# A change to a kernel

A Trainium2 kernel in raw Bass. Each change is traced through the code before it is run; then its result is given, and at the end why.

## The inputs

From the reference program:

~~~python
kernel_name = 'mk_conv_preact_d2_conv_nhwc256_r4_9e721c'
~~~

The reference program's inputs, by name, type and shape:

~~~text
x: float32 [8, 32, 32, 64]
L0_conv_wg: float32 [3, 3, 64]
L0_conv_wg1: float32 [3, 3, 64]
L0_conv_g_gamma: float32 [64]
L0_conv_g_beta: float32 [64]
L0_conv_g_mean: float32 [64]
L0_conv_g_var: float32 [64]
L0_conv_g1_gamma: float32 [64]
L0_conv_g1_beta: float32 [64]
L0_conv_g1_mean: float32 [64]
L0_conv_g1_var: float32 [64]
L0_conv_out_gamma: float32 [64]
L0_conv_out_beta: float32 [64]
L0_conv_out_mean: float32 [64]
L0_conv_out_var: float32 [64]
L1_conv_w_offset: float32 [3, 3, 64, 27]
L1_conv_b_offset: float32 [27]
L1_conv_filt: float32 [64, 64, 3, 3]
~~~

## The kernel

This version passes the check below.

~~~python
import concourse.bass as bass
from concourse import mybir
from contextlib import ExitStack
import numpy as np
B, H, W, C = 8, 32, 32, 64
P = 128
UNITS = B
SIDES = P // H
WS = W // SIDES
WC = WS * C
GROUP_SIZE = 2
GROUPS = C // GROUP_SIZE
K2 = 9
OFFS = 3 * K2
DT, BN_EPS, GN_EPS = 0.2, 0.001, 1e-05
STEPS = 5
NDIR = 5
LO = 2
TY = TX = H + LO + 1
ENTRY = 4 * C
ENTRIES = B * TY * TX
CLIP_LOW, CLIP_HIGH = -float(LO), H + 0.5
PAIRS = WS // 2
LEFT, RIGHT = PAIRS, PAIRS + 1
SLOTS = PAIRS + 2
COLS = 4
GROUPS_U = WS // COLS
TAP_PAIRS = (K2 + 1) // 2
PARTS = ((0, 4), (4, TAP_PAIRS))
NB = 7
TABLE_DMAS = 2 * SIDES
NAMES = ("ones", "eye", "prev", "next", "diff", "diff2", "smooth", "smooth_neg",
         "diff_in_left", "diff_at_left", "diff_in_right", "diff_at_right",
         "smooth_neg_in_left", "smooth_neg_at_left", "smooth_in_right", "smooth_at_right",
         "minus", "prev_neg", "next_neg", "halo")
PLACE = {name: i * P for i, name in enumerate(NAMES)}
C_MASK = len(NAMES) * P
C_BASE = C_MASK + C
C_ALL = C_BASE + WS * 2 * K2
CONST_PARTS = ((0, PLACE["eye"]), (PLACE["eye"], PLACE["diff"]), (PLACE["diff"], PLACE["minus"]),
               (PLACE["minus"], C_MASK), (C_MASK, C_ALL))
BESIDE = ("sum1 centre1 square1 scale1 turn", "grad den conv-0 log seed", "dterms conv-1 da own coef",
          "pde-0 pde-1", "pde-2 pde-3", "pde-4 final sum2 centre2", "square2 scale2 halo turn2", "off samp")
ORDER = [(0, piece) for part in BESIDE for piece in part.split()]
for u in range(UNITS):
    for w in range(WS):
        if u + 1 < UNITS:
            ORDER += [(u + 1, piece) for piece in BESIDE[w].split()]
        ORDER.append((u, f"column-{w}"))
FILLS = {"sum1": [("sum1", 0, 0, "dve", "sum1")],
         "square1": [("square1", 0, 1, "dve", "square1")],
         "turn": [("turn", 0, 2, "act", "turn"), ("turn", 1, 3, "dve", "turn")],
         "grad": [("gx", 0, 0, None, ""), ("gy", 0, 1, None, "")],
         "conv-0": [("conv", 0, 2, "act", "conv-0")],
         "conv-1": [("conv", 1, 3, "act", "conv-1")],
         "own": [("own", 0, 3, "dve", "coef")],
         "coef": [("edge", 0, 0, "act", "coef")],
         "sum2": [("sum2", 0, 0, "dve", "sum2")],
         "square2": [("square2", 0, 1, "dve", "square2")],
         "halo": [("halo", 0, 0, "act", "halo")],
         "turn2": [("turn2", 0, 2, "act", "turn2"), ("turn2", 1, 3, "dve", "turn2")],
         "off": [("off", 0, 1, "act", "samp")]}
PLAN = [(u,) + fill for u, piece in ORDER for fill in FILLS.get(piece, [])]
AT = {fill[:3]: n for n, fill in enumerate(PLAN)}
WHEN = {(u, piece): n for n, (u, piece) in enumerate(ORDER)}
EMPTIED = {}
for engine in ("act", "dve"):
    mine = sorted((WHEN[f[0], f[5]], n) for n, f in enumerate(PLAN) if f[4] == engine)
    for count, (_, n) in enumerate(mine):
        EMPTIED[PLAN[n][:3]] = (engine, count + 1)
def build_program(nc, x_in, taps_in, offw_in, filt_in, bn_in, offb_in, const_in, out_dram):
    f32, i32, u32 = mybir.dt.float32, mybir.dt.int32, mybir.dt.uint32
    ALU, ACT, AX = mybir.AluOpType, mybir.ActivationFunctionType, mybir.AxisListType
    table = nc.dram_tensor("table", [ENTRIES, ENTRY], f32, kind="Internal").ap()
    table_y = table.rearrange("(b y x) e -> b y x e", b=B, y=TY)
    with ExitStack() as ctx:
        def sb(name, shape, dt=f32):
            return ctx.enter_context(nc.sbuf_tensor(name, shape, dt))
        def sem(name):
            return ctx.enter_context(nc.semaphore(name))
        const = sb("const", [P, C_ALL])
        M = {name: const[:, at:at + P] for name, at in PLACE.items()}
        eye, minus = M["eye"], M["minus"]
        same_c = const[:, C_MASK:C_MASK + C]
        base_pos = const[:, C_BASE:C_ALL].rearrange("p (w o) -> p w o", o=2 * K2)
        taps = sb("taps", [P, 3, 4, 2])
        conv_w = sb("conv_w", [P, 3, 4, 2 * C])
        off_w = sb("off_w", [P, 3, 4 * OFFS])
        filt = sb("filt", [P, TAP_PAIRS, C])
        off_b = sb("off_b", [P, OFFS])
        bn = sb("bn", [P, 4, 3, C])
        bn_scale = sb("bn_scale", [P, 3, C])
        bn_shift = sb("bn_shift", [P, 3, C])
        x1 = [sb(f"x1_{u}", [P, WC]) for u in range(UNITS)]
        xc = sb("xc", [P, WC])
        squares = sb("squares", [P, WC])
        xn = sb("xn", [P, WC])
        xn2 = sb("xn2", [P, WS + 2, C])
        xT = sb("xT", [P, 3, SLOTS * P])
        gates = sb("gates", [P, WS, 2, C])
        d_gates = sb("d_gates", [P, WS, 2, C])
        b_more = sb("b_more", [P, WC])
        t_arr = sb("t_arr", [P, WC])
        log_t = sb("log_t", [P, WC])
        r_arr = sb("r_arr", [P, WC])
        p_arr = sb("p_arr", [P, WC])
        d_arr = sb("d_arr", [P, WC])
        c0 = sb("c0", [P, WC])
        force = sb("force", [P, WC])
        edge = sb("edge", [P, 2 * C])
        coef = sb("coef", [P, NDIR, WC])
        prod = sb("prod", [P, NDIR, WC])
        gvar = sb("gvar", [P, GROUPS])
        gve = sb("gve", [P, GROUPS])
        grstd = sb("grstd", [P, GROUPS])
        gtmp = sb("gtmp", [P, GROUPS])
        scalars = sb("scalars", [P, 5])
        one, b_const, log_const, minus_one, gn_eps = (scalars[:, i:i + 1] for i in range(5))
        unused = sb("unused", [P, 1])
        pos = sb("pos", [P, WS * 2 * K2])
        low = sb("low", [P, WS * 2 * K2])
        above = sb("above", [P, WS * 2 * K2])
        pos_int = sb("pos_int", [P, WS * 2 * K2], i32)
        mask = sb("mask", [P, WS * K2])
        bottom = sb("bottom", [P, WS * K2])
        top = sb("top", [P, WS * K2])
        corner_w = sb("corner_w", [P, 2, WS, K2 * 4])
        index = sb("index", [P, UNITS * WS * K2], u32)
        pixels = sb("pixels", [P, NB, K2, ENTRY])
        weighted = sb("weighted", [P, 2, 4, 2 * TAP_PAIRS, C])
        sampled_T = sb("sampled_T", [P, 2, TAP_PAIRS * P])
        banks = ctx.enter_context(nc.psum_tensor("banks", [P, 8, WC], f32))
        b_sq, a_sq, dp, delta = (banks[:, i, :] for i in range(4))
        turned = banks[:, 4:6, :]
        out_ps = [banks[:, 6, k * COLS * C:(k + 1) * COLS * C] for k in range(2)]
        per_group_w = COLS * 4 * K2
        weights_now = [banks[:, 7, k * per_group_w:(k + 1) * per_group_w] for k in range(2)]
        mean_ps = banks[:, 7, 2 * per_group_w:2 * per_group_w + GROUPS]
        rstd_ps = banks[:, 7, 2 * per_group_w + GROUPS:2 * per_group_w + 2 * GROUPS]
        s_const = [sem(f"const_in{i}") for i in range(len(CONST_PARTS))]
        s_taps, s_offw, s_filt, s_bn, s_offb = (
            sem(n) for n in ("taps_in", "offw_in", "filt_in", "bn_in", "offb_in"))
        s_x = [sem(f"x_in{u}") for u in range(UNITS)]
        s_setup = sem("constants_set")
        s_zeros = sem("zeros_ready")
        s_cleared = sem("table_cleared")
        s_table = sem("table_written")
        s_conv_w = sem("conv_w_ready")
        s_bn_ve = sem("bn_var_eps_ready")
        s_bn_sd = sem("bn_sd_ready")
        s_full = sem("bank_full")
        s_act = sem("bank_emptied_by_act")
        s_dve = sem("bank_emptied_by_dve")
        s_centred = sem("centred_ready")
        s_square = sem("squares_ready")
        s_sd = sem("sd_ready")
        s_xn = sem("xn_ready")
        s_b = sem("squared_gradients_ready")
        s_t = sem("t_ready")
        s_seed = sem("reciprocal_seed_ready")
        s_p = sem("p_ready")
        s_dp = sem("d_ready")
        s_p_ps = sem("p_in_psum")
        s_c0 = sem("c0_ready")
        s_edge = sem("edge_ready")
        s_coef = sem("coefficients_ready")
        s_init = sem("h_set")
        s_seeded = sem("target_seeded")
        s_prod = sem("products_ready")
        s_h = sem("h_ready")
        s_y = sem("y_scaled")
        s_shifted = sem("y_shifted")
        s_layer = sem("layer_added")
        s_xn2 = sem("xn2_ready")
        s_pos = sem("positions_read")
        s_index = sem("index_ready")
        s_corners = sem("corner_weights_ready")
        s_pixels = [sem(f"pixels_in{j}") for j in range(NB)]
        s_weights = sem("weights_of_group_in_psum")
        s_weighted = sem("weighted")
        s_part = sem("part_turned")
        s_sT = sem("sampled_T_ready")
        s_out = sem("column_filtered")
        s_x2 = sem("group_added")
        s_store = sem("stored")
        s_v = sem("vector_step")
        s_a = sem("scalar_step")
        block = ctx.enter_context(nc.Block())
        def wc(a):
            return a.rearrange("p (w c) -> p w c", c=C)
        def bank(u, what, q=0):
            return banks[:, PLAN[AT[u, what, q]][3], :]
        def full(u, what, q=0):
            return AT[u, what, q] + 1
        def emptied(u, what, q=0):
            engine, count = EMPTIED[u, what, q]
            return {"act": s_act, "dve": s_dve}[engine], count
        def per_group(a, cols):
            return a.unsqueeze(1).unsqueeze(3).to_broadcast([P, cols, GROUPS, GROUP_SIZE])
        def grouped(a):
            return a.rearrange("p (w g j) -> p w g j", g=GROUPS, j=GROUP_SIZE)
        def every_col(a, cols):
            return a.unsqueeze(1).to_broadcast([P, cols, a.shape[1]])
        def target(m):
            return banks[:, (2, 3)[m % 2], :]
        def source(m):
            return banks[:, (3, 2)[m % 2], :]
        def xn2_own():
            return xn2[:, 1:WS + 1, :].rearrange("p w c -> p (w c)")
        def rows(a):
            return a.rearrange("p (w h) -> p w h", h=H)
        EDGE = slice(H, 2 * P - H)
        EDGE_T = slice(LEFT * P + H, (RIGHT + 1) * P - H)
        def shifted_rows(dst, src, dh):
            if dh == 0:
                return dst[:, :, 1:H], src[:, :, 0:H - 1]
            if dh == 2:
                return dst[:, :, 0:H - 1], src[:, :, 1:H]
            return dst, src
        @block.sync
        def _(sp):
            def load_x(u):
                for s in range(SIDES):
                    sp.dma_start(x1[u][s * H:(s + 1) * H, :],
                                 x_in[u * H:(u + 1) * H, s * WC:(s + 1) * WC]).then_inc(s_x[u], 16)
            def load_const(i):
                a, b = CONST_PARTS[i]
                sp.dma_start(const[:, a:b], const_in[:, a:b]).then_inc(s_const[i], 16)
            load_x(0)
            load_const(0)
            load_const(1)
            sp.dma_start(bn[:, :, :, :].rearrange("p a b c -> p (a b c)"),
                         bn_in.to_broadcast([P, 12 * C])).then_inc(s_bn, 16)
            sp.dma_start(taps[:, :, :, :].rearrange("p a b c -> p (a b c)"), taps_in).then_inc(s_taps, 16)
            load_const(4)
            load_const(2)
            load_const(3)
            sp.dma_start(off_w[:, :, :].rearrange("p a c -> p (a c)"), offw_in).then_inc(s_offw, 16)
            sp.dma_start(off_b[:, :], offb_in.to_broadcast([P, OFFS])).then_inc(s_offb, 16)
            sp.dma_start(filt[:, :, :].rearrange("p k f -> p (k f)"), filt_in).then_inc(s_filt, 16)
            for u in range(1, UNITS):
                load_x(u)
            sp.wait_ge(s_zeros, 1)
            for b in range(B):
                sp.dma_start(table[b * TY * TX:(b + 1) * TY * TX, :].rearrange("(y x) e -> y x e", y=TY),
                             corner_w[0:TY, :, :, :].rearrange("p t w k -> p (t w k)")[:, 0:ENTRY]
                             .unsqueeze(1).to_broadcast([TY, TX, ENTRY])).then_inc(s_cleared, 16)
            sp.wait_ge(s_cleared, 16 * B)
            def write_table(u):
                sp.wait_ge(*emptied(u, "halo"))
                for s in range(SIDES):
                    count = WS + 1 if s == 0 else WS
                    side = xn2[s * H:(s + 1) * H, WS + 1 - count:WS + 1, :]
                    pairs = bass.AP(tensor=side.tensor, offset=side.offset,
                                    ap=[list(side.ap[0]), [C, count], [1, 2 * C]])
                    at = LO + (s + 1) * WS - count
                    for k in range(2):
                        sp.dma_start(table_y[u, LO - k:LO - k + H, at:at + count,
                                             k * 2 * C:(k + 1) * 2 * C], pairs).then_inc(s_table, 16)
            def store(u, g):
                sp.wait_ge(s_x2, u * GROUPS_U + g + 1)
                cols = slice(g * COLS * C, (g + 1) * COLS * C)
                for s in range(SIDES):
                    sp.dma_start(out_dram[u * H:(u + 1) * H, s * WC + g * COLS * C:s * WC + (g + 1) * COLS * C],
                                 x1[u][s * H:(s + 1) * H, cols]).then_inc(s_store, 16)
            write_table(0)
            for u in range(UNITS):
                if u + 1 < UNITS:
                    store(u, 0)
                    write_table(u + 1)
                    store(u, 1)
                else:
                    store(u, 0)
                    store(u, 1)
            sp.wait_ge(s_store, 16 * SIDES * UNITS * GROUPS_U)
        @block.gpsimd
        def _(pool):
            pool.memset(corner_w[:, :, :, :].rearrange("p t w k -> p (t w k)")[:, 0:ENTRY], 0.0).then_inc(s_zeros, 1)
            for tile, value in ((one, 1.0), (b_const, 3.5), (log_const, -0.4), (minus_one, -1.0), (gn_eps, GN_EPS)):
                pool.memset(tile, value)
            pool.memset(xT[:, :, :].rearrange("p d n -> p (d n)"), 0.0)
            pool.memset(xn2[:, 0, :], 0.0)
            pool.memset(weighted[:, :, :, K2, :], 0.0).then_inc(s_setup, 1)
            for u in range(UNITS):
                pool.wait_ge(s_table, 16 * TABLE_DMAS * (u + 1))
                pool.wait_ge(s_index, u + 1)
                for w in range(WS):
                    col = u * WS + w
                    if col >= NB:
                        pool.wait_ge(s_weighted, col - NB + 1)
                    for k in range(K2):
                        at = col * K2 + k
                        pool.indirect_dma_start(
                            out=pixels[:, col % NB, k, :], out_offset=None, in_=table,
                            in_offset=bass.IndirectOffsetOnAxis(ap=index[:, at:at + 1], axis=0),
                        ).then_inc(s_pixels[col % NB], 16)
        @block.vector
        def _(dve):
            steps = [0]
            def seq(ins):
                steps[0] += 1
                ins.then_inc(s_v, 1)
                dve.wait_ge(s_v, steps[0])
            def group_sum(u, what, dst):
                dve.wait_ge(s_full, full(u, what))
                dve.tensor_reduce(dst, bank(u, what)[:, 0:P].rearrange("p (w g j) -> p g w j", g=GROUPS, j=GROUP_SIZE),
                                  AX.XY, ALU.add).then_inc(s_dve, 1)
                dve.wait_ge(*emptied(u, what))
            def centre(u):
                dve.tensor_tensor(grouped(xc[:, :]), grouped(x1[u][:, :]), per_group(mean_ps, WS), ALU.subtract)\
                   .then_inc(s_centred, 1)
            def variance(u, which):
                group_sum(u, f"square{which}", gvar[:, :])
                seq(dve.tensor_scalar(gve[:, :], gvar[:, :], GN_EPS, None, ALU.add))
            def scale(u, which, dst):
                dve.wait_ge(s_sd, 2 * u + which)
                seq(dve.reciprocal(grstd[:, :], grstd[:, :]))
                seq(dve.tensor_tensor(gtmp[:, :], grstd[:, :], grstd[:, :], ALU.mult))
                seq(dve.scalar_tensor_tensor(gtmp[:, :], gtmp[:, :], -0.5, gve[:, :], ALU.mult, ALU.mult))
                seq(dve.scalar_tensor_tensor(rstd_ps, gtmp[:, :], 1.5, grstd[:, :], ALU.add, ALU.mult))
                return dve.tensor_tensor(dst, grouped(xc[:, :]), per_group(rstd_ps, WS), ALU.mult)
            def parameters():
                dve.wait_ge(s_bn, 16)
                gamma, beta, mean, var = (bn[:, i, :, :] for i in range(4))
                dve.tensor_scalar(var, var, BN_EPS, None, ALU.add).then_inc(s_bn_ve, 1)
                dve.wait_ge(s_bn_sd, 1)
                seq(dve.reciprocal(bn_scale[:, :, :], bn_scale[:, :, :]))
                seq(dve.tensor_tensor(bn_shift[:, :, :], bn_scale[:, :, :], bn_scale[:, :, :], ALU.mult))
                seq(dve.scalar_tensor_tensor(bn_shift[:, :, :], bn_shift[:, :, :], -0.5, var, ALU.mult, ALU.mult))
                seq(dve.scalar_tensor_tensor(bn_scale[:, :, :], bn_shift[:, :, :], 1.5, bn_scale[:, :, :],
                                             ALU.add, ALU.mult))
                seq(dve.tensor_tensor(bn_scale[:, :, :], bn_scale[:, :, :], gamma, ALU.mult))
                seq(dve.tensor_tensor(bn_shift[:, :, :], bn_scale[:, :, :], mean, ALU.mult))
                seq(dve.tensor_tensor(bn_shift[:, :, :], beta, bn_shift[:, :, :], ALU.subtract))
                seq(dve.tensor_scalar(bn_scale[:, 0:2, :], bn_scale[:, 0:2, :], 0.5, None, ALU.mult))
                seq(dve.tensor_scalar(bn_shift[:, 0:2, :], bn_shift[:, 0:2, :], 0.5, None, ALU.mult))
                dve.wait_ge(s_const[4], 16)
                dve.wait_ge(s_taps, 16)
                cells = conv_w[:, :, :, :].rearrange("p a b (g c) -> p (a b g) c", c=C)
                seq(dve.tensor_tensor(cells, same_c.unsqueeze(1).to_broadcast([P, 24, C]),
                                      taps[:, :, :, :].rearrange("p a b g -> p (a b g)").unsqueeze(2)
                                      .to_broadcast([P, 24, C]), ALU.mult))
                flat = conv_w[:, :, :, :].rearrange("p a b c -> p (a b) c")
                dve.tensor_tensor(flat, flat, bn_scale[:, 0:2, :].rearrange("p g c -> p (g c)").unsqueeze(1)
                                  .to_broadcast([P, 12, 2 * C]), ALU.mult).then_inc(s_conv_w, 1)
            def turned_edges(u, what):
                dve.wait_ge(s_full, full(u, what, 1))
                if u == 0 and what == "turn":
                    dve.wait_ge(s_setup, 1)
                for dh in range(3):
                    ins = dve.tensor_copy(*shifted_rows(rows(xT[:, dh, EDGE_T]), rows(bank(u, what, 1)[:, EDGE]), dh))
                ins.then_inc(s_dve, 1)
            def diffusion(u):
                dve.wait_ge(s_seed, u + 1)
                seed, t, r = dp, t_arr[:, :], r_arr[:, :]
                seq(dve.scalar_tensor_tensor(t, t, 0.4, seed, ALU.subtract, ALU.mult))
                seq(dve.scalar_tensor_tensor(r, t, 2.0, seed, ALU.subtract, ALU.mult, reverse0=True))
                dve.scalar_tensor_tensor(p_arr[:, :], b_sq, 1.0, r, ALU.add, ALU.mult).then_inc(s_p, 1)
                dve.wait_ge(s_p, u + 1)
                dve.scalar_tensor_tensor(dp, a_sq, 1.0, p_arr[:, :], ALU.add, ALU.mult).then_inc(s_dp, 1)
                dve.wait_ge(s_dp, u + 1)
                seq(dve.scalar_tensor_tensor(a_sq, a_sq, 1.0, r, ALU.add, ALU.mult))
            def gate_terms(u):
                dve.wait_ge(s_c0, u + 1)
                dve.tensor_tensor(force[:, :], dp, xn[:, :], ALU.mult)
                dve.wait_ge(*emptied(u, "conv", 1))
                seq(dve.tensor_tensor(d_gates[:, :, :, :], wc(dp).unsqueeze(2).to_broadcast([P, WS, 2, C]),
                                      gates[:, :, :, :], ALU.mult))
            def coefficients(u):
                p, q = wc(b_sq), wc(a_sq)
                dx, dy = d_gates[:, :, 0, :], d_gates[:, :, 1, :]
                left, below, right, up = (wc(coef[:, i, :]) for i in range(1, 5))
                dve.wait_ge(s_p_ps, u + 1)
                dve.tensor_tensor(edge[:, 0:C], p[:, 0, :], dx[:, 0, :], ALU.subtract)
                dve.tensor_tensor(edge[:, C:2 * C], p[:, WS - 1, :], dx[:, WS - 1, :], ALU.add).then_inc(s_edge, 1)
                dve.tensor_tensor(left[:, 0:WS - 1, :], p[:, 1:WS, :], dx[:, 1:WS, :], ALU.subtract)
                dve.tensor_tensor(right[:, 1:WS, :], p[:, 0:WS - 1, :], dx[:, 0:WS - 1, :], ALU.add)
                dve.tensor_tensor(below[:, :, 0:C - 1], q[:, :, 1:C], dy[:, :, 1:C], ALU.subtract)
                dve.tensor_tensor(below[:, :, C - 1:C], q[:, :, 0:1], dy[:, :, 0:1], ALU.subtract)
                dve.tensor_tensor(up[:, :, 1:C], q[:, :, 0:C - 1], dy[:, :, 0:C - 1], ALU.add)
                dve.tensor_tensor(up[:, :, 0:1], q[:, :, C - 1:C], dy[:, :, C - 1:C], ALU.add).then_inc(s_coef, 1)
                dve.wait_ge(s_full, full(u, "own"))
                dve.tensor_tensor(coef[:, 0, :], delta, d_arr[:, :], ALU.mult).then_inc(s_dve, 1)
            def step(u, m):
                n = u * STEPS + m
                if m == 0:
                    dve.wait_ge(s_init, u + 1)
                    dve.wait_ge(s_coef, u + 1)
                else:
                    dve.wait_ge(s_prod, 3 * n)
                seq(dve.tensor_tensor(target(m), c0[:, :], source(m) if m == 0 else target(m), ALU.mult))
                dve.tensor_tensor(target(m), target(m), force[:, :], ALU.add).then_inc(s_seeded, 1)
                if m:
                    dve.wait_ge(s_h, n)
                else:
                    dve.wait_ge(*emptied(u, "edge"))
                    dve.wait_ge(*emptied(u, "own"))
                for dirs in (slice(1, 5, 2), slice(2, 5, 2)):
                    dve.tensor_tensor(prod[:, dirs, :], coef[:, dirs, :],
                                      source(m).unsqueeze(1).to_broadcast([P, 2, WC]), ALU.mult).then_inc(s_prod, 1)
                dve.tensor_tensor(prod[:, 0, :], coef[:, 0, :], source(m), ALU.mult).then_inc(s_prod, 1)
            def final(u):
                dve.wait_ge(s_h, (u + 1) * STEPS)
                dve.tensor_tensor(wc(target(0)), wc(target(0)), every_col(bn_scale[:, 2, :], WS), ALU.mult)\
                   .then_inc(s_y, 1)
                dve.wait_ge(s_shifted, u + 1)
                dve.scalar_tensor_tensor(x1[u][:, :], target(0), 0.0, x1[u][:, :], ALU.max, ALU.add)\
                   .then_inc(s_layer, 1)
            def sampling(u):
                def wo(a):
                    return a.rearrange("p (w o) -> p w o", o=2 * K2)
                def wk(a):
                    return a.rearrange("p (w k) -> p w k", k=K2)
                ps, lo, ab, mk, bt, tp = pos[:, :], low[:, :], above[:, :], mask[:, :], bottom[:, :], top[:, :]
                z = bank(u, "off")[:, 0:WS * OFFS].rearrange("p (w o) -> p w o", o=OFFS)
                dve.wait_ge(s_full, full(u, "off"))
                dve.tensor_tensor(wo(ps), z[:, :, 0:2 * K2], base_pos, ALU.add).then_inc(s_pos, 1)
                dve.wait_ge(s_pos, u + 1)
                seq(dve.tensor_scalar(ps, ps, CLIP_LOW, CLIP_HIGH, ALU.max, ALU.min))
                seq(dve.tensor_copy(pos_int[:, :], ps))
                seq(dve.tensor_copy(lo, pos_int[:, :]))
                seq(dve.tensor_tensor(ab, lo, ps, ALU.is_gt))
                seq(dve.tensor_tensor(lo, lo, ab, ALU.subtract))
                entry = ab[:, 0:WS * K2]
                seq(dve.scalar_tensor_tensor(wk(entry), wo(lo)[:, :, 0:K2], float(TX), wo(lo)[:, :, K2:2 * K2],
                                             ALU.mult, ALU.add))
                at = u * WS * K2
                dve.tensor_scalar(index[:, at:at + WS * K2], entry, float(u * TY * TX + LO * TX + LO), None,
                                  ALU.add).then_inc(s_index, 1)
                seq(dve.tensor_tensor(ps, ps, lo, ALU.subtract))
                dy, dx = wo(ps)[:, :, 0:K2], wo(ps)[:, :, K2:2 * K2]
                corner = corner_w[:, u % 2, :, :].rearrange("p w (k j) -> p w k j", j=4)
                dve.wait_ge(*emptied(u, "off"))
                dve.wait_ge(s_cleared, 16 * B)
                seq(dve.tensor_tensor(wk(bt), wk(mk), dy, ALU.mult))
                seq(dve.tensor_tensor(tp, mk, bt, ALU.subtract))
                seq(dve.tensor_tensor(corner[:, :, :, 3], wk(bt), dx, ALU.mult))
                seq(dve.tensor_tensor(corner[:, :, :, 2], wk(bt), corner[:, :, :, 3], ALU.subtract))
                seq(dve.tensor_tensor(corner[:, :, :, 1], wk(tp), dx, ALU.mult))
                dve.tensor_tensor(corner[:, :, :, 0], wk(tp), corner[:, :, :, 1], ALU.subtract)\
                   .then_inc(s_corners, 1)
                dve.wait_ge(s_corners, u + 1)
            def add_group(big):
                u, g = divmod(big, GROUPS_U)
                dve.wait_ge(s_out, (big + 1) * COLS)
                here = x1[u][:, g * COLS * C:(g + 1) * COLS * C]
                dve.tensor_tensor(here, out_ps[big % 2], here, ALU.add).then_inc(s_x2, 1)
            def column(u, w):
                col = u * WS + w
                big, j = divmod(col, COLS)
                if j == 0:
                    dve.tensor_copy(weights_now[big % 2], corner_w[:, u % 2, w:w + COLS, :].rearrange("p w k -> p (w k)"))\
                       .then_inc(s_weights, 1)
                    dve.wait_ge(s_weights, big + 1)
                dve.wait_ge(s_pixels[col % NB], (col // NB + 1) * 16 * K2)
                if col >= 2:
                    dve.wait_ge(s_part, (col - 1) * len(PARTS))
                weights = weights_now[big % 2][:, j * 4 * K2:(j + 1) * 4 * K2].rearrange("p (k q) -> p k q", q=4)
                dve.tensor_tensor(weighted[:, col % 2, :, 0:K2, :].rearrange("p q k c -> p k q c"),
                                  pixels[:, col % NB, :, :].rearrange("p k (q c) -> p k q c", c=C),
                                  weights.unsqueeze(3).to_broadcast([P, K2, 4, C]), ALU.mult).then_inc(s_weighted, 1)
                if j == 1 and big:
                    add_group(big - 1)
            def piece(u, name, i):
                if name in ("sum1", "sum2"):
                    group_sum(u, name, mean_ps)
                elif name in ("centre1", "centre2"):
                    centre(u)
                elif name == "square1":
                    variance(u, 1)
                elif name == "square2":
                    variance(u, 2)
                elif name == "scale1":
                    scale(u, 1, grouped(xn[:, :])).then_inc(s_xn, 1)
                elif name == "turn":
                    turned_edges(u, "turn")
                    if u == 0:
                        parameters()
                elif name == "den":
                    dve.wait_ge(s_b, u + 1)
                    dve.scalar_tensor_tensor(t_arr[:, :], a_sq, 1.4, b_more[:, :], ALU.add, ALU.mult).then_inc(s_t, 1)
                elif name == "seed":
                    diffusion(u)
                elif name == "da":
                    gate_terms(u)
                elif name == "coef":
                    coefficients(u)
                elif name == "pde":
                    step(u, i)
                elif name == "final":
                    final(u)
                elif name == "scale2":
                    if u:
                        dve.wait_ge(s_table, 16 * TABLE_DMAS * u)
                    scale(u, 2, grouped(xn2_own())).then_inc(s_xn2, 1)
                elif name == "turn2":
                    turned_edges(u, "turn2")
                elif name == "samp":
                    if u == 0:
                        dve.wait_ge(s_const[4], 16)
                    sampling(u)
                elif name == "column":
                    column(u, i)
            for u, part in ORDER:
                name, _, i = part.partition("-")
                piece(u, name, int(i or 0))
            add_group(UNITS * GROUPS_U - 1)
        @block.scalar
        def _(act):
            steps = [0]
            def seq(ins):
                steps[0] += 1
                ins.then_inc(s_a, 1)
                act.wait_ge(s_a, steps[0])
            def prepare(function):
                act.activation(unused[:, :], one, function)
            def norm_root(u, which):
                act.wait_ge(*emptied(u, f"square{which}"))
                act.activation(grstd[:, :], gvar[:, :], ACT.Sqrt, bias=gn_eps).then_inc(s_sd, 1)
            def turned_main(u, what):
                act.wait_ge(s_full, full(u, what, 0))
                for dh in (1, 0, 2):
                    ins = act.activation(*shifted_rows(rows(xT[:, dh, 0:PAIRS * P]), rows(bank(u, what, 0)), dh),
                                         ACT.Copy)
                ins.then_inc(s_act, 1)
            def gradients(u):
                act.wait_ge(s_full, full(u, "gx"))
                seq(act.activation(b_sq, b_sq, ACT.Square, scale=0.5))
                act.activation(b_more[:, :], b_sq, ACT.Identity, bias=b_const, scale=2.5)
                act.wait_ge(s_full, full(u, "gy"))
                act.activation(a_sq, a_sq, ACT.Square, scale=0.5).then_inc(s_b, 1)
            def d_terms(u):
                act.wait_ge(s_p, u + 1)
                act.activation(b_sq, p_arr[:, :], ACT.Copy).then_inc(s_p_ps, 1)
                act.wait_ge(s_dp, u + 1)
                act.activation(d_arr[:, :], dp, ACT.Copy)
                act.activation(c0[:, :], dp, ACT.Identity, bias=minus_one, scale=5.0).then_inc(s_c0, 1)
            def coefficients(u):
                act.wait_ge(s_full, full(u, "edge"))
                act.activation(coef[:, 1, WC - C:WC], bank(u, "edge")[:, 0:C], ACT.Copy)
                act.activation(coef[:, 3, 0:C], bank(u, "edge")[:, C:2 * C], ACT.Copy).then_inc(s_act, 1)
                act.wait_ge(*emptied(u, "own"))
                act.activation(delta, xn[:, :], ACT.Copy).then_inc(s_init, 1)
            def column(col):
                if col >= 2:
                    act.wait_ge(s_out, col - 1)
                for r, (a, b) in enumerate(PARTS):
                    act.wait_ge(s_part, col * len(PARTS) + r + 1)
                    act.activation(sampled_T[:, col % 2, a * P:b * P], turned[:, r, 0:(b - a) * P], ACT.Copy)\
                       .then_inc(s_sT, 1)
            def piece(u, name, i):
                if name in ("centre1", "centre2"):
                    act.wait_ge(s_centred, 2 * u + int(name[-1]))
                    act.activation(squares[:, :], xc[:, :], ACT.Square).then_inc(s_square, 1)
                elif name == "square1":
                    norm_root(u, 1)
                    if u == 0:
                        act.wait_ge(s_bn_ve, 1)
                        act.activation(bn_scale[:, :, :], bn[:, 3, :, :], ACT.Sqrt).then_inc(s_bn_sd, 1)
                    prepare(ACT.Ln)
                elif name == "square2":
                    norm_root(u, 2)
                    prepare(ACT.Sigmoid)
                elif name in ("turn", "turn2"):
                    turned_main(u, name)
                elif name == "grad":
                    gradients(u)
                elif name == "conv":
                    act.wait_ge(s_full, full(u, "conv", i))
                    act.activation(gates[:, i * 4:(i + 1) * 4, :, :].rearrange("p w g c -> p (w g c)"),
                                   bank(u, "conv", i), ACT.Relu).then_inc(s_act, 1)
                elif name == "log":
                    act.wait_ge(s_t, u + 1)
                    seq(act.activation(log_t[:, :], t_arr[:, :], ACT.Ln, bias=log_const))
                elif name == "seed":
                    act.activation(dp, log_t[:, :], ACT.Exp, scale=-1.0).then_inc(s_seed, 1)
                    prepare(ACT.Sqrt)
                elif name == "dterms":
                    d_terms(u)
                elif name == "coef":
                    coefficients(u)
                elif name == "halo":
                    act.wait_ge(s_full, full(u, "halo"))
                    act.activation(xn2[:, WS + 1, :], bank(u, "halo")[:, 0:C], ACT.Copy).then_inc(s_act, 1)
                elif name == "samp":
                    act.wait_ge(s_pos, u + 1)
                    z = bank(u, "off")[:, 0:WS * OFFS].rearrange("p (w o) -> p w o", o=OFFS)
                    act.activation(mask[:, :].rearrange("p (w k) -> p w k", k=K2), z[:, :, 2 * K2:OFFS], ACT.Sigmoid)\
                       .then_inc(s_act, 1)
                    prepare(ACT.Sqrt)
                elif name == "column":
                    column(u * WS + i)
            act.wait_ge(s_setup, 1)
            prepare(ACT.Sqrt)
            for u, part in ORDER:
                name, _, i = part.partition("-")
                piece(u, name, int(i or 0))
        @block.tensor
        def _(pe):
            def wait_bank_empty(u, what, q=0):
                n = AT[u, what, q]
                before = [f for f in PLAN[:n] if f[3] == PLAN[n][3]]
                if before and before[-1][4]:
                    pe.wait_ge(*emptied(*before[-1][:3]))
            def mm(dst, lhsT, rhs, start=False, stop=False):
                return pe.matmul(dst, lhsT, rhs, start=start, stop=stop, skip_group_check=True)
            def flip(dst, data, moved, start=True, stop=True):
                return pe.matmul(dst, data, moved, start=start, stop=stop, is_transpose=True, skip_group_check=True)
            def group_sum(u, what, src):
                wait_bank_empty(u, what)
                for i in range(WC // P):
                    ins = mm(bank(u, what)[:, 0:P], M["ones"], src[:, i * P:(i + 1) * P], i == 0, i == WC // P - 1)
                ins.then_inc(s_full, 1)
            def turn(u, what, src):
                wait_bank_empty(u, what, 0)
                for i in range(PAIRS):
                    ins = flip(bank(u, what, 0)[:, i * P:(i + 1) * P], src[:, i * P:(i + 1) * P], eye)
                ins.then_inc(s_full, 1)
                wait_bank_empty(u, what, 1)
                flip(bank(u, what, 1)[:, 0:P], src[:, (PAIRS - 1) * P:PAIRS * P], M["prev"])
                flip(bank(u, what, 1)[:, P:2 * P], src[:, 0:P], M["next"]).then_inc(s_full, 1)
            def gradients(u):
                x, last = xn[:, :], WC - C
                wait_bank_empty(u, "gx")
                dst = bank(u, "gx")
                mm(dst[:, 0:last], M["smooth"], x[:, C:], True)
                mm(dst[:, C:], M["smooth_neg"], x[:, 0:last])
                mm(dst[:, 0:C], M["smooth_neg_in_left"], x[:, last:])
                mm(dst[:, 0:C], M["smooth_neg_at_left"], x[:, C:2 * C])
                mm(dst[:, last:], M["smooth_in_right"], x[:, 0:C])
                mm(dst[:, last:], M["smooth_at_right"], x[:, last - C:last], stop=True).then_inc(s_full, 1)
                wait_bank_empty(u, "gy")
                dst = bank(u, "gy")
                mm(dst, M["diff2"], x, True)
                mm(dst[:, 0:last], M["diff"], x[:, C:])
                mm(dst[:, C:], M["diff"], x[:, 0:last])
                mm(dst[:, 0:C], M["diff_in_left"], x[:, last:])
                mm(dst[:, 0:C], M["diff_at_left"], x[:, C:2 * C])
                mm(dst[:, last:], M["diff_in_right"], x[:, 0:C])
                mm(dst[:, last:], M["diff_at_right"], x[:, last - C:last], stop=True).then_inc(s_full, 1)
            def spread(dst, first, w3, slots, dh, width, cols, stop):
                for k, slot in enumerate(slots):
                    at = {LEFT: -2, RIGHT: WS}.get(slot, 2 * slot) - 1
                    a, b = max(at, first), min(at + 4, first + cols)
                    ins = mm(dst[:, (a - first) * width:(b - first) * width], xT[:, dh, slot * P:(slot + 1) * P],
                             w3[:, (a - at) * width:(b - at) * width], stop=stop and k == len(slots) - 1)
                return ins
            def depthwise(u, q):
                wait_bank_empty(u, "conv", q)
                mm(bank(u, "conv", q).rearrange("p (w n) -> p w n", n=2 * C), eye,
                   every_col(bn_shift[:, 0:2, :].rearrange("p g c -> p (g c)"), 4), True)
                for dh in range(3):
                    ins = spread(bank(u, "conv", q), 4 * q, conv_w[:, dh, :, :].rearrange("p a b -> p (a b)"),
                                 ((LEFT, 0, 1, 2), (1, 2, 3, RIGHT))[q], dh, 2 * C, 4, dh == 2)
                ins.then_inc(s_full, 1)
            def offsets(u):
                for q in range(2):
                    pe.wait_ge(*emptied(u, "turn2", q))
                wait_bank_empty(u, "off")
                dst = bank(u, "off")[:, 0:WS * OFFS]
                mm(dst.rearrange("p (w o) -> p w o", o=OFFS), eye, every_col(off_b[:, :], WS), True)
                for dh in range(3):
                    ins = spread(dst, 0, off_w[:, dh, :], (LEFT, 0, 1, 2, 3, RIGHT), dh, OFFS, WS, dh == 2)
                ins.then_inc(s_full, 1)
            def own_sums(u):
                pe.wait_ge(*emptied(u, "conv", 0))
                wait_bank_empty(u, "own")
                gx, gy, dst = gates[:, :, 0, :], gates[:, :, 1, :], wc(bank(u, "own"))
                mm(dst[:, 0:WS - 1, :], eye, gx[:, 1:WS, :], True)
                mm(dst[:, WS - 1, :], M["next"], gx[:, 0, :])
                mm(dst[:, 1:WS, :], minus, gx[:, 0:WS - 1, :])
                mm(dst[:, 0, :], M["prev_neg"], gx[:, WS - 1, :])
                mm(dst[:, :, 0:C - 1], eye, gy[:, :, 1:C])
                mm(dst[:, :, C - 1:C], eye, gy[:, :, 0:1])
                mm(dst[:, :, 1:C], minus, gy[:, :, 0:C - 1])
                mm(dst[:, :, 0:1], minus, gy[:, :, C - 1:C], stop=True).then_inc(s_full, 1)
            def edges(u):
                pe.wait_ge(s_edge, u + 1)
                pe.wait_ge(s_coef, u + 1)
                wait_bank_empty(u, "edge")
                mm(bank(u, "edge")[:, 0:C], M["next"], edge[:, 0:C], True)
                mm(bank(u, "edge")[:, C:2 * C], M["prev"], edge[:, C:2 * C], stop=True).then_inc(s_full, 1)
            def step(u, m):
                n = u * STEPS + m
                T = wc(target(m))
                left, below, right, up = (wc(prod[:, i, :]) for i in range(1, 5))
                pe.wait_ge(s_seeded, n + 1)
                pe.wait_ge(s_prod, 3 * n + 1)
                mm(T[:, 1:WS, :], eye, left[:, 0:WS - 1, :])
                mm(T[:, 0, :], M["prev"], left[:, WS - 1, :])
                mm(T[:, 0:WS - 1, :], eye, right[:, 1:WS, :])
                mm(T[:, WS - 1, :], M["next"], right[:, 0, :])
                pe.wait_ge(s_prod, 3 * n + 2)
                mm(T[:, :, 1:C], eye, below[:, :, 0:C - 1])
                mm(T[:, :, 0:1], eye, below[:, :, C - 1:C])
                mm(T[:, :, 0:C - 1], eye, up[:, :, 1:C])
                mm(T[:, :, C - 1:C], eye, up[:, :, 0:1])
                pe.wait_ge(s_prod, 3 * n + 3)
                mm(T, eye, wc(prod[:, 0, :]), stop=True).then_inc(s_h, 1)
            def filtered(col):
                big, j = divmod(col, COLS)
                if j == 0 and big:
                    pe.wait_ge(s_x2, big)
                pe.wait_ge(s_sT, (col + 1) * len(PARTS))
                for k in range(TAP_PAIRS):
                    ins = mm(out_ps[big % 2][:, j * C:(j + 1) * C], sampled_T[:, col % 2, k * P:(k + 1) * P],
                             filt[:, k, :], k == 0, k == TAP_PAIRS - 1)
                ins.then_inc(s_out, 1)
            def column(col):
                pe.wait_ge(s_weighted, col + 1)
                for r, (a, b) in enumerate(PARTS):
                    if col:
                        pe.wait_ge(s_sT, (col - 1) * len(PARTS) + r + 1)
                    for k in range(a, b):
                        for q in range(4):
                            ins = flip(turned[:, r, (k - a) * P:(k - a + 1) * P],
                                       weighted[:, col % 2, q, 2 * k:2 * k + 2, :].rearrange("p k c -> p (k c)"),
                                       eye, q == 0, q == 3)
                    ins.then_inc(s_part, 1)
                if col:
                    filtered(col - 1)
            def piece(u, name, i):
                if name == "sum1":
                    if u == 0:
                        pe.wait_ge(s_const[0], 16)
                    pe.wait_ge(s_x[u], 16 * SIDES)
                    group_sum(u, "sum1", x1[u][:, :])
                elif name in ("square1", "square2"):
                    pe.wait_ge(s_square, 2 * u + int(name[-1]))
                    group_sum(u, name, squares[:, :])
                elif name == "turn":
                    pe.wait_ge(s_xn, u + 1)
                    if u == 0:
                        pe.wait_ge(s_const[1], 16)
                    turn(u, "turn", xn[:, :])
                elif name == "grad":
                    if u == 0:
                        pe.wait_ge(s_const[2], 16)
                    gradients(u)
                elif name == "conv":
                    if i == 0:
                        if u == 0:
                            pe.wait_ge(s_conv_w, 1)
                            pe.wait_ge(s_const[3], 16)
                        for q in range(2):
                            pe.wait_ge(*emptied(u, "turn", q))
                    depthwise(u, i)
                elif name == "own":
                    own_sums(u)
                elif name == "coef":
                    edges(u)
                elif name == "pde":
                    step(u, i)
                elif name == "final":
                    pe.wait_ge(s_y, u + 1)
                    mm(wc(target(0)), eye, every_col(bn_shift[:, 2, :], WS), stop=True).then_inc(s_shifted, 1)
                elif name == "sum2":
                    pe.wait_ge(s_layer, u + 1)
                    group_sum(u, "sum2", x1[u][:, :])
                elif name == "halo":
                    pe.wait_ge(s_xn2, u + 1)
                    wait_bank_empty(u, "halo")
                    mm(bank(u, "halo")[:, 0:C], M["halo"], xn2[:, 1, :], True, True).then_inc(s_full, 1)
                elif name == "turn2":
                    turn(u, "turn2", xn2_own())
                elif name == "off":
                    if u == 0:
                        pe.wait_ge(s_offw, 16)
                        pe.wait_ge(s_offb, 16)
                    offsets(u)
                elif name == "column":
                    if u == 0 and i == 0:
                        pe.wait_ge(s_filt, 16)
                        pe.wait_ge(s_setup, 1)
                    column(u * WS + i)
            for u, part in ORDER:
                name, _, i = part.partition("-")
                piece(u, name, int(i or 0))
            filtered(UNITS * WS - 1)
def constants():
    p = np.arange(P)
    h, side = p % H, p // H
    row_of, row_to = h[:, None], h[None, :]
    side_of, side_to = side[:, None], side[None, :]
    same_side, same_row = side_of == side_to, row_of == row_to
    in_left, in_right = side_of == side_to - 1, side_of == side_to + 1
    up = np.where(h > 0, h - 1, 1)
    down = np.where(h < H - 1, h + 1, H - 2)
    above = (row_of == up[None, :]).astype(np.float32)
    below = (row_of == down[None, :]).astype(np.float32)
    diff, smooth = below - above, below + 2 * same_row + above
    at_left, at_right = same_side & (side_to == 0), same_side & (side_to == SIDES - 1)
    prev = same_row & (side_of == (side_to - 1) % SIDES)
    nxt = same_row & (side_of == (side_to + 1) % SIDES)
    m = {"ones": np.full((P, P), 1.0 / (H * W * GROUP_SIZE)), "eye": np.eye(P), "minus": -np.eye(P),
         "prev": prev, "next": nxt, "prev_neg": -prev.astype(np.float32), "next_neg": -nxt.astype(np.float32),
         "halo": same_row & in_right,
         "diff": diff * same_side, "diff2": 2 * diff * same_side,
         "smooth": smooth * same_side, "smooth_neg": -smooth * same_side,
         "diff_in_left": diff * in_left, "diff_at_left": diff * at_left,
         "diff_in_right": diff * in_right, "diff_at_right": diff * at_right,
         "smooth_neg_in_left": -smooth * in_left, "smooth_neg_at_left": -smooth * at_left,
         "smooth_in_right": smooth * in_right, "smooth_at_right": smooth * at_right}
    c = np.zeros((P, C_ALL), np.float32)
    for name in NAMES:
        c[:, PLACE[name]:PLACE[name] + P] = m[name]
    c[:, C_MASK:C_MASK + C] = (p % C)[:, None] == np.arange(C)[None, :]
    k = np.arange(K2)
    base = np.zeros((P, WS, 2 * K2), np.float32)
    base[:, :, 0:K2] = h[:, None, None] - 1 + (k // 3)[None, None, :]
    base[:, :, K2:] = (side[:, None, None] * WS + np.arange(WS)[None, :, None]) - 1 + (k % 3)[None, None, :]
    c[:, C_BASE:C_ALL] = base.reshape(P, -1)
    return c
def by_parity(w):
    none = np.zeros_like(w[:, 0])
    even = np.stack([w[:, 2], w[:, 1], w[:, 0], none], 0)
    odd = np.stack([none, w[:, 2], w[:, 1], w[:, 0]], 0)
    both = np.stack([even, odd], 0)
    return both.transpose(0, 3, 2, 1, 4).reshape(P, 3, 4, -1)
def tap_pairs(filt):
    taps = np.pad(filt.reshape(C, C, K2), ((0, 0), (0, 0), (0, 2 * TAP_PAIRS - K2)))
    return np.ascontiguousarray(taps.reshape(C, C, TAP_PAIRS, 2).transpose(3, 1, 2, 0).reshape(P, -1))
def kernel(x, L0_conv_wg, L0_conv_wg1, L0_conv_g_gamma, L0_conv_g_beta, L0_conv_g_mean, L0_conv_g_var,
           L0_conv_g1_gamma, L0_conv_g1_beta, L0_conv_g1_mean, L0_conv_g1_var, L0_conv_out_gamma,
           L0_conv_out_beta, L0_conv_out_mean, L0_conv_out_var, L1_conv_w_offset, L1_conv_b_offset,
           L1_conv_filt):
    import concourse.bacc as bacc
    from concourse.bass_utils import run_bass_kernel_spmd
    bn = np.stack([L0_conv_g_gamma, L0_conv_g1_gamma, L0_conv_out_gamma,
                   L0_conv_g_beta, L0_conv_g1_beta, L0_conv_out_beta,
                   L0_conv_g_mean, L0_conv_g1_mean, L0_conv_out_mean,
                   L0_conv_g_var, L0_conv_g1_var, L0_conv_out_var], 0)
    arrays = {
        "x_in": np.ascontiguousarray(np.asarray(x).reshape(B * H, W * C)),
        "taps_in": np.ascontiguousarray(by_parity(np.stack([np.asarray(L0_conv_wg), np.asarray(L0_conv_wg1)], -1))
                                        .reshape(P, -1)),
        "offw_in": np.ascontiguousarray(by_parity(np.asarray(L1_conv_w_offset)).reshape(P, -1)),
        "filt_in": tap_pairs(np.asarray(L1_conv_filt)),
        "bn_in": np.ascontiguousarray(bn.reshape(1, 12 * C)),
        "offb_in": np.ascontiguousarray(np.asarray(L1_conv_b_offset).reshape(1, OFFS)),
        "const_in": constants(),
    }
    nc = bacc.Bacc("TRN2", target_bir_lowering=False, num_devices=1)
    args = [nc.dram_tensor(n, a.shape, mybir.dt.from_np(a.dtype), kind="ExternalInput").ap()
            for n, a in arrays.items()]
    out = nc.dram_tensor("out_dram", [B * H, W * C], mybir.dt.float32, kind="ExternalOutput").ap()
    build_program(nc, *args, out)
    r = run_bass_kernel_spmd(nc, [arrays], core_ids=[0])
    return r.results[0]["out_dram"].reshape(B, H, W, C)
~~~

## The check

Each version is built for the chip and then run in the instruction-level simulator with its race detector on. The run must end, and the outputs must be finite and agree with the reference within bounds. A version can fail by a data race, a semaphore race, a deadlock, NaN or inf, wrong values, a read of memory that it has not written, or a refusal by the build. The simulator fills memory that was never written with NaN and refuses most reads of bytes that still belong to an earlier tile.

## Change 1, to the kernel above

~~~diff
--- before.py
+++ after.py
@@ -459,7 +459,7 @@
                 dve.tensor_tensor(weighted[:, col % 2, :, 0:K2, :].rearrange("p q k c -> p k q c"),
                                   pixels[:, col % NB, :, :].rearrange("p k (q c) -> p k q c", c=C),
                                   weights.unsqueeze(3).to_broadcast([P, K2, 4, C]), ALU.mult).then_inc(s_weighted, 1)
-                if j == 1 and big:
+                if j == 2 and big:
                     add_group(big - 1)
             def piece(u, name, i):
                 if name in ("sum1", "sum2"):
@@ -772,10 +772,12 @@
                     if u == 0 and i == 0:
                         pe.wait_ge(s_filt, 16)
                         pe.wait_ge(s_setup, 1)
-                    column(u * WS + i)
+                    else:
+                        column(u * WS + i - 1)
             for u, part in ORDER:
                 name, _, i = part.partition("-")
                 piece(u, name, int(i or 0))
+            column(UNITS * WS - 1)
             filtered(UNITS * WS - 1)
 def constants():
     p = np.arange(P)
~~~

### Trace

1. Hunks.
 - DVE `column`: the test before `add_group(big - 1)` goes from `j == 1` to `j == 2`. It touches `s_out`, `s_x2`, `out_ps` (bank 6) and `x1`.
 - PE `piece`, "column": slot (0, 0) keeps only the `s_filt` and `s_setup` waits. Every other slot runs `column(u * WS + i - 1)`. It touches banks 4, 5, 6, `s_weighted`, `s_sT`, `s_part`, `s_out`.
 - PE tail: `column(UNITS * WS - 1)` is added before `filtered(UNITS * WS - 1)`.

2. Coverage. SIDES = 4, WS = 8, UNITS = 8, so there are 64 columns. Slots 1..63 run PE columns 0..62, and the tail runs 63. Each `column(c)` with c > 0 calls `filtered(c-1)`, and the tail calls `filtered(63)`. All columns are done once, in order; final totals are unchanged (`s_part` 128, `s_out` 64).

3. Does moving `add_group` break its handshake? Take big = 1. `add_group(0)` now stands in DVE slot 6, after multiply 6, and waits `s_out >= 4`. `filtered(3)` is called in PE `column(4)`, now slot 5. `filtered(4)`, in PE `column(5)`, slot 6, waits `s_x2 >= 1`, given by `add_group(0)`. DVE multiply 6 waits `s_part >= 10`, which is PE column 4, slot 5. No cycle between DVE and PE here. In bank 6 the DVE read lies between `filtered(3)` and `filtered(4)`, both guarded, so no collision. For the last group, the final `add_group(15)` waits `s_out >= 64`, supplied by the tail.

4. Does the DVE multiply still get its `s_part`? Column c waits `(c - 1) * 2`, i.e. PE column c-2, now in PE slot c-1. That precedes DVE slot c, so the distance alone is not a cycle.

5. ScalarE was not shifted. In slot c it runs `column(c)`, which waits `s_part >= col * len(PARTS) + r + 1`: PE column c. PE now issues that in slot c+1, after the PE pieces of `BESIDE[c+1]` for unit u+1. The question is whether those pieces need ScalarE work from slot c+1.

6. Slot 0 to 1. ORDER at u = 0, w = 0 has unit 1's "sum1 centre1 square1 scale1 turn", then `column-0`. ScalarE finishes its part of turn(1), then waits `s_part >= 1`. In slot 1 PE runs grad(1) and conv-0(1). Gx needs bank 0, last filled by sum1(1), emptied by DVE. Gy needs bank 1, filled by square1(1), emptied by DVE. Conv-0 needs both turn fills emptied, from slot 0. Then PE `column(0)` waits `s_weighted >= 1`, from DVE slot 0. It closes: `s_part` reaches 2 and ScalarE leaves column 0.

7. Slot 1 to 2. ScalarE in slot 1 runs grad, conv-0, log, seed of unit 1. Den on DVE gets `s_b`, and seed follows. ScalarE then enters `column(1)` and waits `s_part >= 3`. Only PE `column(1)` raises it, in slot 2, after unit 1's "dterms conv-1 da own coef".
 - PE conv-1(1): bank 3 was last filled by turn q = 1, emptied by DVE; it issues.
 - PE `own_sums(1)`: `emptied(1, "conv", 0)` is met in slot 1. Then `wait_bank_empty(u, "own")`: own is in bank 3, and the fill before it in PLAN is conv-1 of unit 1, with emptier "act" at piece `conv-1`.
 - The count: unit 0 gives ScalarE seven empties (turn, conv-0, conv-1, edge, halo, turn2, off). Unit 1 adds turn 8, conv-0 9, conv-1 10. PE waits `s_act >= 10`.

8. The tenth increment is the Relu in ScalarE's conv-1(1), placed in ORDER slot 2, after `column-1` in its program. ScalarE stands at `s_part >= 3` with `s_act` = 9. PE stands at `s_act >= 10` with `s_part` = 2. Each needs what lies behind the other's wait. No other engine increments `s_act` or `s_part`, and the Trainium skill (PSUM page) describes the ScalarE queue as strict FIFO, so the later Relu cannot pass.

9. Could something fail earlier? Until slot 2, PE column 0 reads a weighted tile guarded by `s_weighted`, and no bank guard was removed. The `q == K2` half of `weighted` is zeroed before `s_setup`, still awaited at PE slot (0, 0). The initial unit-0 pieces contain no columns and are unchanged.

10. Weighing: the group handshake and final counts hold. The ScalarE to PE cycle in unit 0's slots 1 and 2 arises on every schedule, before any output group is stored. The run is expected to stop with PE, ScalarE and then the other engines waiting.

Verdict before the run: it deadlocks (chance of passing: 2 in 100).

### Result

The version deadlocked.

~~~text
DeadlockException: Deadlock detected!
simulate(): machine quiescent with 48 timeline(s) still parked — deadlock:
  core 0 I-114: parked on SemWait { wait: SyncWait { sync_type: semaphore, id: 164, ant_name: Some("group_added"), wait_mode: sem_ge_imm, wait_value: Some(1), wait_reg: None }, receive_overhead_ns: 0 }
  core 0 I-2295: parked on SemWait { wait: SyncWait { sync_type: semaphore, id: 138, ant_name: Some("c0_ready"), wait_mode: sem_ge_imm, wait_value: Some(2), wait_reg: None }, receive_overhead_ns: 7 }
  core 0 I-3665: parked on SemWait { wait: SyncWait { sync_type: semaphore, id: 161, ant_name: Some("part_turned"), wait_mode: sem_ge_imm, wait_value: Some(3), wait_reg: None }, receive_overhead_ns: 8 }
[cut]
~~~

## Trying a fix

Step 8 found it: `part_turned` >= 3 is ScalarE in `column(1)`; `c0_ready` >= 2 is DVE in `gate_terms(1)`, and `group_added` >= 1 is SP's `store(0, 0)`, both downstream. PE's wait lies in the cut part. ScalarE's columns must move one slot as well.

~~~diff
--- before.py
+++ after.py
@@ -590,5 +590,6 @@
                     prepare(ACT.Sqrt)
                 elif name == "column":
-                    column(u * WS + i)
+                    if u or i:
+                        column(u * WS + i - 1)
             act.wait_ge(s_setup, 1)
             prepare(ACT.Sqrt)
@@ -596,4 +597,5 @@
                 name, _, i = part.partition("-")
                 piece(u, name, int(i or 0))
+            column(UNITS * WS - 1)
         @block.tensor
         def _(pe):
~~~

ScalarE now runs the Relu of conv-1 for unit 1 before `column(1)`, so PE gets its tenth `s_act`. Both engines run column c in slot c + 1, and both tails run column 63. `EMPTIED` counts do not include columns. DVE needs only PE column c - 2, and `s_out` reaches each `add_group` from the preceding slot. The remaining risk is an ordering between units that the old interleaving supplied; the explicit waits appear to cover it. Chance of passing: 94 in 100.

The patched version passed the check.

The pass confirms that the three shifted parts, with both tails, keep order in the simulator; the patched version was not run on a chip. The patch cures the cycle, keeps both hunks of the change, and gives up ScalarE's column copies in their old slots. "`s_out` reaches each `add_group` from the preceding slot" is false for `add_group(15)`: its last count comes from `filtered(63)` in PE's tail. No run tested `j == 2` alone.

## Why change 1 failed

The deciding rule is in the code: two engines that run their waits in program order deadlock when the increment that each one's wait still needs lies behind the other's wait. Before the change PE's column c stood in slot c, so the `s_part` increments that ScalarE's wait needs lay ahead of PE's waits in the next slot's pieces. The skill's PSUM page calls the ScalarE queue strict FIFO, so a chip would hang too (not run).

The trace in hindsight. The verdict before the run was right. Steps 7 and 8 decided it, and they hold. The result confirms ScalarE's wait directly; PE's wait for ten is recounted from the code, since its line is cut from the message. Step 9 is false in "The `q == K2` half of `weighted`": q has values 0 to 3, and the memset `weighted[:, :, :, K2, :]` clears tap index 9 of ten, not a half. Step 3's finding that the moved `add_group` is harmless is consistent with the patched version, which keeps `j == 2`.

To carry over. When one engine's share of a software-pipelined loop is moved a slot later, check each engine that waits on it: the interleaved pieces the mover now meets first must not need work that the waiting engine issues after its wait.
